# Filler matmuls on the tensor engine at the sparse steps of the attention pipeline, with one new semaphore

A Trainium2 kernel in raw Bass, reviewed for correctness before it was run.

## The reference

~~~python
import numpy as np
import jax
import jax.numpy as jnp
def _softmax(x, axis=-1):
    return jax.nn.softmax(x, axis=axis)
def _gelu(x):
    return jax.nn.gelu(x, approximate=True)
def _silu(x):
    return jax.nn.silu(x)
def _sigmoid(x):
    return jax.nn.sigmoid(x)
def _layernorm(x, axis=-1, eps=1e-05):
    m = jnp.mean(x, axis=axis, keepdims=True)
    v = jnp.var(x, axis=axis, keepdims=True)
    return (x - m) / jnp.sqrt(v + eps)
def _scatter_add(tgt, idx, src, axis=0):
    return tgt.at[idx].add(src)
def _segment_sum(src, seg, n):
    return jax.ops.segment_sum(src, seg, n)
kernel_name = 'mk_perceiver_d1_seqx_r4_72737c'
def setup_inputs(seed: int=0):
    np.random.seed(seed)
    _w = jnp.asarray
    def _rec_inputs():
        import jax
        import jax.numpy as jnp
        _rk = jax.random.key(seed)
        x = -0.0005207 + 1.001 * jax.random.normal(jax.random.fold_in(_rk, 1), (16, 64, 256), jnp.float32)
        _lenS = 64 - jax.random.randint(jax.random.fold_in(_rk, 7), (16,), 0, max(1, 64 // 4) + 1, jnp.int32)
        _lenS2 = 1601 - jax.random.randint(jax.random.fold_in(_rk, 8), (16,), 0, max(1, 1601 // 4) + 1, jnp.int32)
        _ctx_1024P = jax.random.normal(jax.random.fold_in(_rk, 11), (16, 16, 256), jnp.float32)
        _ctx_1024c = jax.random.dirichlet(jax.random.fold_in(_rk, 511), 0.3 * jnp.ones((16,), jnp.float32), (16, 1601))
        _ctx_1024t = jnp.einsum('bsk,bkd->bsd', _ctx_1024c, _ctx_1024P)
        _ctx_1024t = _ctx_1024t * jax.lax.rsqrt(jnp.mean(jnp.square(_ctx_1024t)) + 1e-12) * 0.953939
        ctx_1024 = -0.000514642 + 1.00011 * (_ctx_1024t + 0.3 * jax.random.normal(jax.random.fold_in(_rk, 611), (16, 1601, 256), jnp.float32))
        return (x, ctx_1024)
    x, ctx_1024 = _rec_inputs()
    def _L0_xattn_setup():
        import jax, jax.numpy as jnp
        import numpy as np
        import math
        B, S, D, H = (1, 512, 256, 16)
        DK = D // H
        DH = 64
        LOG_T_MIN = math.log(0.1)
        LOG_T_MAX = math.log(10.0)
        def _linear(x, W, b):
            return x @ W.T + b
        key = jax.random.key(seed)
        ks = jax.random.split(key, 20)
        p = 0.02
        return {'query': jax.random.normal(ks[0], (B, S, D), jnp.float32), 'key': jax.random.normal(ks[1], (B, S, D), jnp.float32), 'value': jax.random.normal(ks[2], (B, S, D), jnp.float32), 'Wq': jax.random.normal(ks[3], (D, D), jnp.float32) * p, 'bq': jax.random.normal(ks[4], (D,), jnp.float32) * p, 'Wk': jax.random.normal(ks[5], (D, D), jnp.float32) * p, 'bk': jax.random.normal(ks[6], (D,), jnp.float32) * p, 'Wv': jax.random.normal(ks[7], (D, D), jnp.float32) * p, 'bv': jax.random.normal(ks[8], (D,), jnp.float32) * p, 'Wo': jax.random.normal(ks[9], (D, D), jnp.float32) * p, 'bo': jax.random.normal(ks[10], (D,), jnp.float32) * p, 'w1': jax.random.normal(ks[11], (DH, 3), jnp.float32) * 0.3, 'b1': jax.random.normal(ks[12], (DH,), jnp.float32) * 0.1, 'w2': jax.random.normal(ks[13], (DH, DH), jnp.float32) * 0.1, 'b2': jax.random.normal(ks[14], (DH,), jnp.float32) * 0.1, 'w3': jax.random.normal(ks[15], (1, DH), jnp.float32) * 0.1, 'b3': jnp.full((1,), (LOG_T_MIN + LOG_T_MAX) / 2, jnp.float32)}
    _L0_xattn_all = _L0_xattn_setup()
    _L0_xattn_in = {k: v for k, v in _L0_xattn_all.items() if k in ('Wq', 'bq', 'Wk', 'bk', 'Wv', 'bv', 'Wo', 'bo', 'w1', 'b1', 'w2', 'b2', 'w3', 'b3')}
    del _L0_xattn_all
    def _L0_attn_setup():
        import jax, jax.numpy as jnp
        import numpy as np
        B, S, DIM, SDIM = (4, 1024, 256, 64)
        key = jax.random.key(seed)
        ks = jax.random.split(key, 10)
        def lin(k, din, dout):
            return jax.random.normal(k, (din, dout), jnp.float32) / np.float32(np.sqrt(din))
        return {'x': jax.random.normal(ks[0], (B, S, DIM), jnp.float32), 'ln_g': jnp.ones((DIM,), jnp.float32), 'ln_b': jnp.zeros((DIM,), jnp.float32), 'mix_w': jax.random.normal(ks[1], (DIM, 1, 3), jnp.float32) * 0.3, 'mix_b': jnp.zeros((DIM,), jnp.float32), 'Wi': lin(ks[2], DIM, DIM), 'bi': jnp.zeros((DIM,), jnp.float32), 'Wsin': lin(ks[3], DIM, SDIM), 'bsin': jnp.zeros((SDIM,), jnp.float32), 'Wd': lin(ks[4], DIM, SDIM), 'bd': jnp.zeros((SDIM,), jnp.float32), 'Wsel': lin(ks[5], DIM, SDIM), 'bsel': jnp.zeros((SDIM,), jnp.float32), 'Wso': lin(ks[6], SDIM, DIM), 'bso': jnp.zeros((DIM,), jnp.float32), 'Wg': lin(ks[7], DIM, DIM), 'bg': jnp.zeros((DIM,), jnp.float32), 'Wout': lin(ks[8], DIM, DIM), 'bout': jnp.zeros((DIM,), jnp.float32)}
    _L0_attn_all = _L0_attn_setup()
    _L0_attn_in = {k: v for k, v in _L0_attn_all.items() if k in ('ln_g', 'ln_b', 'mix_w', 'mix_b', 'Wi', 'bi', 'Wsin', 'bsin', 'Wd', 'bd', 'Wsel', 'bsel', 'Wso', 'bso', 'Wg', 'bg', 'Wout', 'bout')}
    del _L0_attn_all
    def _L0_ffn_setup():
        import jax, jax.numpy as jnp
        import numpy as np
        BLOCK = 16
        _GRID = jnp.array([0.0, 0.5, 1.0, 1.5, 2.0, 3.0, 4.0, 6.0], dtype=jnp.float32)
        _MID = jnp.array([0.25, 0.75, 1.25, 1.75, 2.5, 3.5, 5.0], dtype=jnp.float32)
        def fp4_quant_dequant(x):
            shape = x.shape
            xb = x.reshape(shape[:-1] + (shape[-1] // BLOCK, BLOCK))
            scale = jnp.max(jnp.abs(xb), axis=-1, keepdims=True) / 6.0
            scale = jnp.maximum(scale, jnp.float32(1e-12))
            xn = xb / scale
            idx = jnp.searchsorted(_MID, jnp.abs(xn))
            q = _GRID[idx] * jnp.sign(xn) * scale
            return q.reshape(shape)
        def fp4_linear(x, w):
            xq = fp4_quant_dequant(x)
            wq = fp4_quant_dequant(w)
            return jnp.einsum('bsk,nk->bsn', xq, wq)
        key = jax.random.key(seed)
        k1, k2, k3, k4 = jax.random.split(key, 4)
        H, I = (256, 704)
        x = jax.random.normal(k1, (4, 1024, H), dtype=jnp.float32)
        w_gate = jax.random.normal(k2, (I, H), dtype=jnp.float32) * 0.02
        w_up = jax.random.normal(k3, (I, H), dtype=jnp.float32) * 0.02
        w_down = jax.random.normal(k4, (H, I), dtype=jnp.float32) * 0.02
        return {'x': x, 'w_gate': w_gate, 'w_up': w_up, 'w_down': w_down}
    _L0_ffn_all = _L0_ffn_setup()
    _L0_ffn_in = {k: v for k, v in _L0_ffn_all.items() if k in ('w_gate', 'w_up', 'w_down')}
    del _L0_ffn_all
    return {'x': x, 'ctx_1024': ctx_1024, 'L0_xattn_Wq': _L0_xattn_in['Wq'], 'L0_xattn_bq': _L0_xattn_in['bq'], 'L0_xattn_Wk': _L0_xattn_in['Wk'], 'L0_xattn_bk': _L0_xattn_in['bk'], 'L0_xattn_Wv': _L0_xattn_in['Wv'], 'L0_xattn_bv': _L0_xattn_in['bv'], 'L0_xattn_Wo': _L0_xattn_in['Wo'], 'L0_xattn_bo': _L0_xattn_in['bo'], 'L0_xattn_w1': _L0_xattn_in['w1'], 'L0_xattn_b1': _L0_xattn_in['b1'], 'L0_xattn_w2': _L0_xattn_in['w2'], 'L0_xattn_b2': _L0_xattn_in['b2'], 'L0_xattn_w3': _L0_xattn_in['w3'], 'L0_xattn_b3': _L0_xattn_in['b3'], 'L0_attn_ln_g': _L0_attn_in['ln_g'], 'L0_attn_ln_b': _L0_attn_in['ln_b'], 'L0_attn_mix_w': _L0_attn_in['mix_w'], 'L0_attn_mix_b': _L0_attn_in['mix_b'], 'L0_attn_Wi': _L0_attn_in['Wi'], 'L0_attn_bi': _L0_attn_in['bi'], 'L0_attn_Wsin': _L0_attn_in['Wsin'], 'L0_attn_bsin': _L0_attn_in['bsin'], 'L0_attn_Wd': _L0_attn_in['Wd'], 'L0_attn_bd': _L0_attn_in['bd'], 'L0_attn_Wsel': _L0_attn_in['Wsel'], 'L0_attn_bsel': _L0_attn_in['bsel'], 'L0_attn_Wso': _L0_attn_in['Wso'], 'L0_attn_bso': _L0_attn_in['bso'], 'L0_attn_Wg': _L0_attn_in['Wg'], 'L0_attn_bg': _L0_attn_in['bg'], 'L0_attn_Wout': _L0_attn_in['Wout'], 'L0_attn_bout': _L0_attn_in['bout'], 'L0_ffn_w_gate': _L0_ffn_in['w_gate'], 'L0_ffn_w_up': _L0_ffn_in['w_up'], 'L0_ffn_w_down': _L0_ffn_in['w_down']}
def reference(x, ctx_1024, L0_xattn_Wq, L0_xattn_bq, L0_xattn_Wk, L0_xattn_bk, L0_xattn_Wv, L0_xattn_bv, L0_xattn_Wo, L0_xattn_bo, L0_xattn_w1, L0_xattn_b1, L0_xattn_w2, L0_xattn_b2, L0_xattn_w3, L0_xattn_b3, L0_attn_ln_g, L0_attn_ln_b, L0_attn_mix_w, L0_attn_mix_b, L0_attn_Wi, L0_attn_bi, L0_attn_Wsin, L0_attn_bsin, L0_attn_Wd, L0_attn_bd, L0_attn_Wsel, L0_attn_bsel, L0_attn_Wso, L0_attn_bso, L0_attn_Wg, L0_attn_bg, L0_attn_Wout, L0_attn_bout, L0_ffn_w_gate, L0_ffn_w_up, L0_ffn_w_down):
    import jax
    import jax.numpy as jnp
    def _L0_xattn_ref(query, key, value, Wq, bq, Wk, bk, Wv, bv, Wo, bo, w1, b1, w2, b2, w3, b3):
        import jax, jax.numpy as jnp
        import numpy as np
        import math
        B, S, D, H = (1, 512, 256, 16)
        DK = D // H
        DH = 64
        LOG_T_MIN = math.log(0.1)
        LOG_T_MAX = math.log(10.0)
        def _linear(x, W, b):
            return x @ W.T + b
        b, sq, d = query.shape
        sk = key.shape[1]
        h, dk = (H, DK)
        Q = _linear(query, Wq, bq).reshape(b, sq, h, dk).transpose(0, 2, 1, 3)
        K = _linear(key, Wk, bk).reshape(b, sk, h, dk).transpose(0, 2, 1, 3)
        V = _linear(value, Wv, bv).reshape(b, sk, h, dk).transpose(0, 2, 1, 3)
        qk = jnp.einsum('bhqd,bhkd->bhqk', Q, K)
        scores = qk / math.sqrt(dk)
        mean_sim = scores.mean(axis=(-2, -1))
        max_sim = scores.max(axis=-1).mean(axis=-1)
        probs = jax.nn.softmax(scores, axis=-1)
        entropy_proxy = jnp.var(probs, axis=-1, ddof=1).mean(axis=-1)
        feats = jnp.stack([mean_sim, max_sim, entropy_proxy], axis=-1)
        hidden = jax.nn.gelu(_linear(feats, w1, b1), approximate=False)
        hidden = jax.nn.gelu(_linear(hidden, w2, b2), approximate=False)
        log_t = jnp.clip(_linear(hidden, w3, b3), LOG_T_MIN, LOG_T_MAX)
        t = jnp.exp(log_t)[..., None]
        attn_scores = qk / (2.0 * t)
        attn = jax.nn.softmax(attn_scores, axis=-1)
        attn = jnp.nan_to_num(attn, nan=0.0)
        out = jnp.einsum('bhqk,bhkd->bhqd', attn, V)
        out = out.transpose(0, 2, 1, 3).reshape(b, sq, d)
        return _linear(out, Wo, bo)
    def _L0_attn_ref(x, ln_g, ln_b, mix_w, mix_b, Wi, bi, Wsin, bsin, Wd, bd, Wsel, bsel, Wso, bso, Wg, bg, Wout, bout):
        import jax, jax.numpy as jnp
        import numpy as np
        B, S, DIM, SDIM = (4, 1024, 256, 64)
        eps = 1e-05
        mu = jnp.mean(x, axis=-1, keepdims=True)
        var = jnp.mean(jnp.square(x - mu), axis=-1, keepdims=True)
        h = (x - mu) * jax.lax.rsqrt(var + eps) * ln_g + ln_b
        hc = jnp.transpose(h, (0, 2, 1))
        mixed = jax.lax.conv_general_dilated(hc, mix_w, window_strides=(1,), padding=[(1, 1)], dimension_numbers=('NCH', 'OIH', 'NCH'), feature_group_count=hc.shape[1])
        mixed = jnp.transpose(mixed + mix_b[None, :, None], (0, 2, 1))
        u = jnp.tanh(mixed @ Wi + bi)
        x_state = jnp.tanh(mixed @ Wsin + bsin)
        decay = jax.nn.sigmoid(mixed @ Wd + bd)
        select = jax.nn.sigmoid(mixed @ Wsel + bsel)
        def step(state, inp):
            dt, xt = inp
            state = dt * state + (1.0 - dt) * xt
            return (state, state)
        init = jnp.zeros((x.shape[0], x_state.shape[-1]), x.dtype)
        _, states = jax.lax.scan(step, init, (jnp.swapaxes(decay, 0, 1), jnp.swapaxes(x_state, 0, 1)))
        states = jnp.swapaxes(states, 0, 1)
        y = select * states @ Wso + bso
        g = jax.nn.sigmoid(mixed @ Wg + bg)
        out = (g * y + (1.0 - g) * u) @ Wout + bout
        return x + out
    def _L0_ffn_ref(x, w_gate, w_up, w_down):
        import jax, jax.numpy as jnp
        import numpy as np
        BLOCK = 16
        _GRID = jnp.array([0.0, 0.5, 1.0, 1.5, 2.0, 3.0, 4.0, 6.0], dtype=jnp.float32)
        _MID = jnp.array([0.25, 0.75, 1.25, 1.75, 2.5, 3.5, 5.0], dtype=jnp.float32)
        def fp4_quant_dequant(x):
            shape = x.shape
            xb = x.reshape(shape[:-1] + (shape[-1] // BLOCK, BLOCK))
            scale = jnp.max(jnp.abs(xb), axis=-1, keepdims=True) / 6.0
            scale = jnp.maximum(scale, jnp.float32(1e-12))
            xn = xb / scale
            idx = jnp.searchsorted(_MID, jnp.abs(xn))
            q = _GRID[idx] * jnp.sign(xn) * scale
            return q.reshape(shape)
        def fp4_linear(x, w):
            xq = fp4_quant_dequant(x)
            wq = fp4_quant_dequant(w)
            return jnp.einsum('bsk,nk->bsn', xq, wq)
        gate = fp4_linear(x, w_gate)
        y = fp4_linear(x, w_up)
        h = jax.nn.silu(gate) * y
        return fp4_linear(h, w_down)
    x = x + _L0_xattn_ref(_layernorm(x, axis=-1), ctx_1024, ctx_1024, L0_xattn_Wq, L0_xattn_bq, L0_xattn_Wk, L0_xattn_bk, L0_xattn_Wv, L0_xattn_bv, L0_xattn_Wo, L0_xattn_bo, L0_xattn_w1, L0_xattn_b1, L0_xattn_w2, L0_xattn_b2, L0_xattn_w3, L0_xattn_b3)
    x = x + _L0_attn_ref(_layernorm(x, axis=-1), L0_attn_ln_g, L0_attn_ln_b, L0_attn_mix_w, L0_attn_mix_b, L0_attn_Wi, L0_attn_bi, L0_attn_Wsin, L0_attn_bsin, L0_attn_Wd, L0_attn_bd, L0_attn_Wsel, L0_attn_bsel, L0_attn_Wso, L0_attn_bso, L0_attn_Wg, L0_attn_bg, L0_attn_Wout, L0_attn_bout)
    x = x + _L0_ffn_ref(_layernorm(x, axis=-1), L0_ffn_w_gate, L0_ffn_w_up, L0_ffn_w_down)
    return x
_drawn_inputs = setup_inputs
def setup_inputs(seed=0):
    import zlib
    import numpy as np
    out = dict(_drawn_inputs(seed))
    spreads = {'L0_attn_ln_g': (1.0, 0.588),
     'L0_attn_ln_b': (0.0, 0.549),
     'L0_attn_mix_b': (0.0, 0.374),
     'L0_attn_bi': (0.0, 0.435),
     'L0_attn_bsin': (0.0, 0.8),
     'L0_attn_bd': (0.0, 0.8),
     'L0_attn_bsel': (0.0, 0.8),
     'L0_attn_bso': (0.0, 0.308),
     'L0_attn_bg': (0.0, 0.8),
     'L0_attn_bout': (0.0, 0.1)}
    factors = {'L0_xattn_Wq': 8.0,
     'L0_xattn_bq': 8.0,
     'L0_xattn_Wk': 8.0,
     'L0_xattn_bk': 8.0,
     'L0_xattn_bv': 8.0,
     'L0_xattn_bo': 2.713,
     'L0_xattn_w1': 8.0,
     'L0_xattn_b1': 8.0,
     'L0_xattn_w2': 8.0,
     'L0_xattn_b2': 8.0,
     'L0_xattn_w3': 8.0,
     'L0_attn_Wd': 5.172,
     'L0_attn_Wsel': 5.677,
     'L0_ffn_w_gate': 3.433,
     'L0_ffn_w_up': 3.032,
     'L0_ffn_w_down': 2.986}
    for name, (base, spread) in spreads.items():
        noise = np.random.default_rng([zlib.crc32(name.encode()), seed]).standard_normal(out[name].shape)
        drawn = base * np.exp(spread * noise) if base else spread * noise
        out[name] = jnp.asarray(drawn.astype(out[name].dtype))
    for name, factor in factors.items():
        out[name] = (out[name] * factor).astype(out[name].dtype)
    return out
~~~

## The kernel before

This version passed the check below.

Parts that the change does not touch are left out, as marked.

~~~python
from contextlib import ExitStack
import concourse.bass as bass
from concourse import mybir
ALU = mybir.AluOpType
ACT = mybir.ActivationFunctionType
AX = mybir.AxisListType
F32 = mybir.dt.float32
F32R = mybir.dt.float32r
I32 = mybir.dt.int32
P = 128
B = 16
SQ = 64
D = 256
DB = D // P
NTOK = B * SQ
TILES = NTOK // P
H = 16
HD = D // H
SK = 1601
NPAIR = H // 2
PPB = NPAIR // DB
QT4 = H // 4
RT = P // PPB
CH = [(0, 400), (400, 400), (800, 400), (1200, 401)]
NCH = len(CH)
CW = max(w for _, w in CH)
KTILES = (SK + P - 1) // P
KLAST = SK - (KTILES - 1) * P
GW = 4 * P
S1U = NCH * NPAIR
VU = (KTILES + 1) // 2
S2U = VU * PPB
DH = 64
SD = 64
FF = 704
FT = (FF + P - 1) // P
FLAST = FF - (FT - 1) * P
FC = FF // 2
QB = 16
EPS = 1e-5
NPR = 5
VR = D + D // 2
NKF = 2
LOG_T_MAX = 2.302585092994046
LOG_T_MIN = -LOG_T_MAX
STEPS = S1U
HALF = P // 2
def before(u):
    return (u - 3, 0) if u >= 3 else ((S1U - 3, S1U - 2, S1U - 1)[(u + 1) % 3], 1)
PJ_PLAN = [(2, ("k", 4, 0)), (5, ("v", 4, 0)), (7, ("k", 5, 0)), (9, ("v", 5, 0)), (10, ("m",)), (12, ("k", 6, 0)),
           (14, ("v", 6, 0)), (17, ("k", 0, 1)), (19, ("v", 0, 1)), (21, ("k", 1, 1)), (23, ("v", 1, 1)),
           (25, ("k", 2, 1)), (27, ("v", 2, 1)), (29, ("k", 3, 1)), (31, ("v", 3, 1))]
N_M = sum(w[0] == "m" for _, w in PJ_PLAN)
N_OLD = sum(w[0] != "m" and w[-1] == 0 for _, w in PJ_PLAN)
N_NEW = len(PJ_PLAN) - N_M - N_OLD
CTX_AT = {3: (5, 0), 7: (6, 0), 10: (0, 1), 15: (1, 1), 20: (2, 1), 24: (3, 1), 28: (4, 1)}
UNTIL = [(lo + w - 1) // (2 * P) for lo, w in CH]
S2_AT = [14 + v for v in range(S2U)]
STATS_AT = [1, 3, 7, 9]
MLP_AT = {4: 0, 5: 1, 6: 2}
N_MLP = len(MLP_AT)
W_AT, GELU_AT, C_AT = 2, 5, 8
FIN_AT = [12, 13]
COL = {}
for _n, _w in [("bq", 2), ("bk", 2), ("bv", 2), ("b1", 1), ("b2", 1), ("b3", 1), ("ln_g", 2), ("ln_b", 2),
               ("mix_w", 6), ("mix_b", 2), ("bi", 2), ("bsin", 1), ("bd", 1), ("bsel", 1), ("bso", 2), ("bg", 2)]:
    COL[_n] = sum(w for _, w in COL.values()), _w
NCOL = sum(w for _, w in COL.values())
NCST = 4
QN = 10
WQ_CALLS = 6
WT_USES = 9
TL_USES = 15
NCONST, NLATE = 11 + 2 + 16, 8
SC_DIFF, SC_SUMS, SC_VAR, SC_CLIP, SC_N = 2, 5, 15, 16, 22
FIN_PV, FIN_N = 4, 8
SETUP_HALVES = 6
SETUP_MV = SETUP_LN = SETUP_HALVES + 2 * TILES
WQ_SLOT = {0: {6: 0, 12: 1, 18: 2, 24: 3}, 1: {10: 4, 16: 5}}
W_SLOT = {1: {12: 0, 14: 1, 16: 2, 18: 3, 21: 4, 24: 5}, 2: {12: 6, 14: 7, 16: 8}}
T_AT = {"wo": 15, "h_t": 21, "state": 24, "u": 26, "g": 28, "y": 30, "out": 32, "x_t": 41, "gate0": 43, "up0": 46,
        "gate1": 48, "up1": 51, "h_t0": 58, "h_t1": 60, "down": 62}
LN_AT = [17, 19, 34]
QUANT_AT = {LN_AT[2] + 1: (0, range(0, 3)), LN_AT[2] + 2: (0, range(3, 7)), LN_AT[2] + 3: (0, range(7, 10)),
            **{T_AT["up1"] + 2 + i: (1, range(2 * i, 2 * i + 2)) for i in range(5)}}
TD_STEPS = ["x1a", "x1", "bn2", "ag2", "xin", "bn3", "base", "ag3", "h0", "c1g0", "c1g1", "c2g0", "c2g1", "c3g0",
            "c3g1", "dec", "dec2", "drive", "selh", "zero", "scan", "ss", "gg", "y0", "y1", "zm", "zt", "x2a", "x2",
            "bn4", "ag4", "xn4", "gate0", "up0", "gate1", "up1", "outs"]
TD = {n: i for i, n in enumerate(TD_STEPS)}
TD_N = len(TD_STEPS)
TA_STEPS = ["ht0", "ht1", "xst", "dec", "sel", "u0", "u1", "g0", "g1", "xq", "th0", "th1", "hq0", "hq1"]
TA = {n: i for i, n in enumerate(TA_STEPS)}
TA_N = len(TA_STEPS)
class Slot:
    def __init__(self, it, r, b=None):
        self.it, self.r, self.b = it, r, b
        self.first = 1 if b is None else 0
        self.par = r % 2
        self.tail = b is None or b >= 3
    def lin(self, k, c=0):
# ... lines 101 to 109 left out
    def second(self, step, lag):
        at, s = (step - lag, self)
        if at < S2_AT[0]:
            at, s = STEPS + at, self.prev()
        return s, (S2_AT.index(at) if at in S2_AT else S2U)
    def td(self, name):
        return self.tile(TD_N, 1 if name is None else TD[name] + 2)
    def ta(self, name):
        return self.tile(TA_N, TA[name] + 1)
    def tl(self, use):
        return self.tile(TL_USES, use + 1)
    def qc(self, call):
        return self.tile(2 * QN, QN * (WQ_CALLS + call + 1))
# ... lines 123 to 126 left out
    def context_at(self, step):
        return step in CTX_AT and self.has(*((-1, B - 2) if CTX_AT[step][1] else (0, B - 1)))
    def place(self, w, off):
        return (self.par + off + w) % NKF
    def has(self, lo, hi):
        return self.b is None or lo <= self.b <= hi
    def pj(self, n):
# ... lines 134 to 145 left out
    def plan(self):
        got = []
        for step, what in PJ_PLAN:
            if what[0] == "m":
                ok = self.has(1, B)
            elif what[-1] == 0:
                ok = self.has(0, B - 1)
            else:
                ok = self.has(-1, B - 2)
            if ok:
                got.append((step, self.pj(len(got)), what))
        return got
def need(eng, sem, value):
    if isinstance(value, int) and value <= 0:
        return
    eng.wait_ge(sem, value)
def run(eng, slot):
    for b in (-1, 0, 1, 2):
        slot(Slot((b - 1) // 2, 1 + (b - 1) % 2, b))
    with eng.bass.Fori(0, B // 2 - 2, engines=(eng.engine,), hint_back_edge=True) as it:
        slot(Slot(it, 1))
        slot(Slot(it, 2))
    for b in range(B - 1, B + 3):
        slot(Slot((b - 1) // 2, 1 + (b - 1) % 2, b))
def build(nc, t, q_dram, out):
    ctx = ExitStack()
    with ctx:
        def sb(name, shape, dt=F32):
            return ctx.enter_context(nc.sbuf_tensor(name, shape, dt))
        def ps(name):
            return ctx.enter_context(nc.psum_tensor(name, [P, 512], F32))
        def sem(name):
            return ctx.enter_context(nc.semaphore(name))
# ... lines 179 to 202 left out
        cr = sb("cr", [P, NKF, 2, DB, 2 * P], F32R)
        kt = [sb(f"kt{i}", [P, DB, SK + 1]) for i in range(2)]
        vt = [sb(f"vt{i}", [P, KTILES * VR]) for i in range(2)]
        xs = xn = vt[0][:, 0:TILES * D].rearrange("p (a b) -> p a b", b=D)
# ... lines 207 to 209 left out
        def vhead(i, k, m, g, r, j):
            at = VR * k + 3 * HD * (4 * g + 2 * (r // 2) + j) + HD * (r % 2)
            return vt[i][0:m, at:at + 2 * HD]
        qbd = [sb(f"qbd{i}", [P, DB, P]) for i in range(2)]
        q2bd = sb("q2bd", [P, DB, P])
        sx = sb("sx", [P, DB, P])
        shrow = sb("shrow", [P, DB, P], F32R)
        ones_r = sb("ones_r", [P, P], F32R)
        ering = sb("ering", [P, 3, CW])
        pring = sb("pring", [P, NPR, GW])
# ... lines 220 to 247 left out
        mixt, ut, gt, zt, xqt = (part(DB * P).rearrange("p (a b) -> p a b", b=P) for _ in range(5))
        rows = part(2 * D).rearrange("p (a b) -> p a b", b=D)
        ht = part(DB * 2 * (SQ + 2)).rearrange("p (g b n) -> p g b n", g=DB, b=2)
        th = part(FC)
        hb = part(FF)
        qa = sb("qa", [P, 3 * D])
        hqt = qa[:, :].rearrange("p (a b) -> p a b", b=P)
        qm = sb("qm", [P, 3 * D])
        sdt = qm[0:SD, :].rearrange("p (a b) -> p a b", b=P)
        qs = sb("qs", [P, 3, 3 * D // QB])
        s1p = [ps(f"s1p{i}") for i in range(3)]
        s2p = [ps(f"s2p{i}") for i in range(2)]
        pvp = ps("pvp")
        pjp = ps("pjp")
        tlp = ps("tlp")
        consts_in = sem("consts_in")
        late_in = sem("late_in")
        xt_in = sem("xt_in")
        ctx_in = [sem(f"ctx_in{i}") for i in range(NKF)]
        ctx_hi, ctx_lo = sem("ctx_hi"), sem("ctx_lo")
        q_out = sem("q_out")
        q_in = [sem(f"q_in{i}") for i in range(2)]
        q_zero = sem("q_zero")
        ht_zero = sem("ht_zero")
        setup = sem("setup")
        setup_act = sem("setup_act")
        setup_pool = sem("setup_pool")
        setup_pe = sem("setup_pe")
        s1_full, s1_max, s1_exp, s1_sum = (sem(n) for n in ("s1_full", "s1_max", "s1_exp", "s1_sum"))
        pj_full, pj_free = sem("pj_full"), sem("pj_free")
        ks_ready = sem("ks_ready")
        mlp_full, mlp_free = sem("mlp_full"), sem("mlp_free")
        sc = sem("sc")
        w_ready, c_ready = (sem(n) for n in ("w_ready", "c_ready"))
        s2_full, s2_exp, pv_done = (sem(n) for n in ("s2_full", "s2_exp", "pv_done"))
        vt_ones = sem("vt_ones")
        fin_c = sem("fin_c")
        qc = sem("qc")
        tl_full = sem("tl_full")
        wt_full, wt_out = sem("wt_full"), sem("wt_out")
        td = sem("td")
        tg = sem("tg")
        ta = sem("ta")
        out_done = sem("out_done")
        def col(name, k=0, n=P):
            return cols[0:n, COL[name][0] + k:COL[name][0] + k + 1]
        block = ctx.enter_context(nc.Block())
        def span(start, size):
            return slice(start, start + size) if isinstance(start, int) else bass.ds(start, size)
        @block.sync
        def _(sp):
            def rowblocks(name):
                return t[name].rearrange("(c p) n -> p c n", p=P)
            sp.dma_start(xs[:, :, :], rowblocks("x")).then_inc(consts_in, 16)
            for w, n in ((wq, "wq"), (wk, "wk"), (wv, "wv")):
                sp.dma_start(w[:, :, :], rowblocks(n)).then_inc(consts_in, 16)
            for w, n in ((ident, "ident"), (blockmask, "blockmask"), (cols, "cols"),
                         (w2s, "w2"), (w3b, "w3b")):
                sp.dma_start(w[:, :], t[n]).then_inc(consts_in, 16)
            sp.dma_start(w1b[:, :, :], t["w1b"]).then_inc(consts_in, 16)
            sp.dma_start(cst[:, :], t["cst"][:, 0:NCST]).then_inc(consts_in, 16)
            head = t["cst"][:, NCST:NCST + QT4 * H].rearrange("p (g i h) -> p g i h", g=DB, i=2)
            for i in range(2):
                half = slice(HALF * i, HALF * i + HALF)
                sp.dma_start(hmask[half, :, :], head[half, :, i, :]).then_inc(consts_in, 16)
            order = t["wo"].rearrange("(g n a i e) d -> g i a e n d", g=DB, n=2, a=2, i=2)
            bias = t["cols"].rearrange("(n a i e) m -> i a e n m", n=2, a=2, i=2)
            for q in range(8):
                g, i, a = q // 4, q // 2 % 2, q % 2
                rows_ = slice(HD * q, HD * q + HD)
                lo = COL["bv"][0]
                sp.dma_start(wo[rows_, :, :], order[g, i, a, :, :, :]).then_inc(consts_in, 16)
# ... lines 320 to 325 left out
            for w in range(NKF):
                load_context(w, w, slice(0, 1))
            sp.wait_ge(setup_act, 8)
            sp.dma_start(q_dram.rearrange("(g p) n -> p g n", p=P), qt).then_inc(q_out, 16)
            sp.wait_ge(q_out, 16)
            def load_queries(par, start):
                src = q_dram[:, span(start, SQ)].rearrange("(g r d) n -> r d g n", g=DB, d=HD)
                for r in range(2 * PPB):
                    i = r % 2
                    sp.dma_start(qbd[par][HD * r:HD * r + HD, :, SQ * i:SQ * i + SQ], src[r, :, :, :]
                                 ).then_inc(q_in[par], 16)
            sp.wait_ge(q_zero, 1)
            load_queries(0, 0)
            def slot(s):
                if s.tail and s.r == 1:
                    need(sp, wt_out, WT_USES)
                    need(sp, td, s.td(None))
                    sp.dma_start(xt[:, :], t["x"][span(s.tile(P), P), :]).then_inc(xt_in, 16)
                for w in range(VU):
                    if s.b is None or -1 <= s.b <= B - 2:
                        if w == 1 and s.has(0, B - 2):
                            if s.has(1, B):
                                need(sp, sc, s.lin(SC_N, 0))
                            load_queries(1 - s.par, s.lin(SQ, SQ))
                        if s.b != -1 or w >= NKF:
                            need(sp, ctx_lo, s.lin(VU, VU + w - 1))
                            load_context(w, s.place(w, 1), span(s.lin(1, 1), 1))
                    if w == VU - 2 and s.tail and s.r == 2:
                        need(sp, td, s.td("outs"))
                        sp.dma_start(out[span(s.tile(P), P), :], outs[:, :]).then_inc(out_done, 16)
# ... lines 356 to 362 left out
                if s.b == 2:
                    sp.wait_ge(wt_out, WT_USES)
                    sp.dma_start(rows[:, :, :], t["rows"]).then_inc(out_done, 16)
            run(sp, slot)
            sp.wait_ge(out_done, 16 * TILES + 16)
        @block.tensor
        def _(pe):
            pe.wait_ge(consts_in, 16 * NCONST)
            banks = [s1p[0], s1p[1], s1p[2], s2p[0]]
            for k in range(4):
                g, half = k % 2, k // 2
                pe.wait_ge(setup, SETUP_LN + 4 * (half + 1))
                for j in range(4):
                    mm = nc.tensor.transpose(banks[k][:, P * j:P * j + P], xn[:, 4 * half + j, P * g:P * g + P],
                                             ident[:, :])
                mm.then_inc(setup_pe, 1)
            for k in range(4):
                g, half = k % 2, k // 2
                pe.wait_ge(setup_act, 4)
                for d in range(DB):
                    mm = nc.tensor.matmul(banks[k][:, :], wq[:, d, P * g:P * g + P],
                                          xnt[:, d, 512 * half:512 * half + 512], start=(d == 0), stop=(d == DB - 1))
                mm.then_inc(setup_pe, 1)
            pe.wait_ge(setup_act, 8)
            pe.wait_ge(setup, SETUP_LN + TILES + 4)
            def project(s, use, what):
                need(pe, pj_free, use)
                if what[0] == "m":
                    need(pe, sc, s.lin(SC_N, 0))
                    for g in range(DB):
                        mm = nc.tensor.matmul(pjp[:, P * g:P * g + P], sx[:, g, :], ident[:, :], start=True, stop=True)
                    mm.then_inc(pj_full, 1)
                    return
# ... lines 396 to 399 left out
                if what[0] == "k":
                    n = 2 * P if w < VU - 1 else KLAST + KLAST % 2
                    for g in range(DB):
                        for cp, wp, d in parts:
                            mm = nc.tensor.matmul(pjp[:, 2 * P * g:2 * P * g + n], wkv[:, 0, wp, d, P * g:P * g + P],
                                                  c[:, cp, d, 0:n], start=(cp + wp + d == 0),
                                                  stop=((cp, d) == (1, 1)))
                else:
                    for j in range(min(2, KTILES - 2 * w)):
                        m = P if 2 * w + j < KTILES - 1 else KLAST
                        for cp, wp, d in parts:
                            mm = nc.tensor.matmul(pjp[0:m, D * j:D * j + D], c[:, cp, d, P * j:P * j + m],
                                                  wkv[:, 1, wp, d, :], start=(cp + wp + d == 0),
                                                  stop=((cp, d) == (1, 1)))
                mm.then_inc(pj_full, 1)
            def temperature(s, n):
                need(pe, mlp_free, s.lin(N_MLP, n - N_MLP))
                if n == 0:
                    need(pe, sc, s.lin(SC_N, SC_VAR - SC_N))
                    if s.tail:
                        need(pe, td, s.td(None if s.r == 1 else "x2a"))
                    if s.has(3, 3):
                        pe.wait_ge(wt_out, WT_USES)
                    if s.b == 2:
                        pe.wait_ge(wt_out, len(W_SLOT[1]))
                    for f in range(3):
                        mm = nc.tensor.matmul(tlp[0:DH, 0:H], w1m[:, f, :], fm[:, f, :, :].rearrange("p i h -> p (i h)"),
                                              start=(f == 0), stop=(f == 2))
                elif n == 1:
                    mm = nc.tensor.matmul(tlp[:, 0:H], w2s[:, :], hid[:, 0, :], start=True, stop=True)
                else:
                    mm = nc.tensor.matmul(tlp[:, 0:H], w3b[:, :], hid[:, 1, :], start=True, stop=True)
                mm.then_inc(mlp_full, 1)
            def scores(s, u):
                c, p = u // NPAIR, u % NPAIR
                g, r = p // PPB, p % PPB
                lo, w = CH[c]
                if u == 0:
                    need(pe, q_in[s.par], s.q32(0))
                if u == (NCH - 1) * NPAIR:
                    need(pe, ks_ready, s.lin(1, 1))
                was, back = before(u)
                need(pe, s1_exp, s.lin(S1U, was + 1 - S1U * back))
                w += c == NCH - 1
                rows = slice(RT * r, RT * r + RT)
                nc.tensor.matmul(s1p[u % 3][:, 0:w], qbd[s.par][rows, g, :], kt[s.par][rows, g, lo:lo + w],
                                 start=True, stop=True).then_inc(s1_full, 1)
            def unit2(v):
                k = 2 * (v // PPB)
                return k, (S2_AT[v] + 2) % PPB, [min(P, SK - P * (k + i)) for i in range(min(2, KTILES - k))]
            def scores2(s, units):
                for v in units:
                    k, r, ms = unit2(v)
                    rows = slice(RT * r, RT * r + RT)
                    if v == 0:
                        need(pe, pj_free, s.after(("m",)))
                    need(pe, s2_exp, s.lin(S2U, v - 1 - S2U))
                    n = len(ms)
                    nc.tensor.matmul(s2p[v % 2][0:ms[0], 0:DB * P * n], ones_r[rows, 0:ms[0]],
                                     shrow[rows, :, :].unsqueeze(1).to_broadcast([RT, n, DB, P]),
                                     start=True, stop=False, skip_group_check=True)
                for i in range(len(unit2(units[0])[2])):
                    for g in range(DB):
                        for v in units:
                            k, r, ms = unit2(v)
                            rows = slice(RT * r, RT * r + RT)
                            lo = P * (k + i)
                            at = P * (DB * i + g)
                            mm = nc.tensor.matmul(s2p[v % 2][0:ms[i], at:at + P],
                                                  kt[1 - s.par][rows, g, lo:lo + ms[i]], q2bd[rows, g, :],
                                                  start=False, stop=True, skip_group_check=True)
                            if i == len(ms) - 1 and g == DB - 1:
                                mm.then_inc(s2_full, 1)
            def values(s, v):
                k, r, ms = unit2(v)
                if v == 0:
                    need(pe, vt_ones, 2)
                    need(pe, fin_c, s.lin(FIN_N, FIN_PV - 2 * FIN_N))
                need(pe, s2_exp, s.lin(S2U, v + 1 - S2U))
                for i in range(len(ms)):
                    for g in range(DB):
                        for j in range(2):
                            q = 2 * g + j
                            at = P * (DB * i + g) + SQ * j
                            mm = nc.tensor.matmul(pvp[32 * q:32 * q + 32, SQ * r:SQ * r + SQ],
                                                  vhead(1 - s.par, k + i, ms[i], g, r, j),
                                                  pring[0:ms[i], v % NPR, at:at + SQ],
                                                  start=(v == 0 and i == 0), stop=(k + i == KTILES - 1),
                                                  skip_group_check=True)
                mm.then_inc(pv_done, 1)
            def weights(s, use):
# ... lines 491 to 493 left out
                if use < 6:
# ... lines 495 to 498 left out
                    for d in range(DB):
                        for j in range(2):
                            mm = nc.tensor.transpose(tlp[:, 2 * P * d + P * j:2 * P * d + P * j + P],
                                                     raw[:, 2 * k + j, P * d:P * d + P], ident[:, :])
                else:
# ... lines 504 to 506 left out
                    for j in range(2):
                        m = min(P, FF - P * (2 * k + j))
                        for d in range(DB):
                            mm = nc.tensor.transpose(tlp[0:m, D * j + P * d:D * j + P * d + P],
                                                     down_raw[:, d, P * (2 * k + j):P * (2 * k + j) + m], ident[:, :])
                mm.then_inc(wt_full, 1)
            def tail(s, pos):
                def blocks(w, rhs):
                    for g in range(DB):
                        for d in range(DB):
                            last = nc.tensor.matmul(tlp[:, P * g:P * g + P], w[:, d, P * g:P * g + P], rhs[:, d, :],
                                                    start=(d == 0), stop=(d == DB - 1))
                    return last
                if pos == T_AT["wo"]:
                    need(pe, fin_c, s.lin(FIN_N, -FIN_N))
                    pe.wait_ge(wt_out, WT_USES)
                    need(pe, td, s.td(None))
                    if s.has(1, B):
                        need(pe, mlp_free, s.lin(N_MLP, 0))
                    for g in range(DB):
                        mm = nc.tensor.matmul(tlp[:, 0:D], attnt[:, g, :], wo[:, g, :], start=(g == 0),
                                              stop=(g == DB - 1))
                elif pos == T_AT["h_t"]:
                    need(pe, td, s.td("h0"))
                    for g in range(DB):
                        mm = nc.tensor.transpose(tlp[:, P * g:P * g + P], h0[:, P * g:P * g + P], ident[:, :])
                elif pos == T_AT["state"]:
                    need(pe, td, s.td("c3g1"))
                    need(pe, ta, s.ta("ht1"))
                    for k in range(3):
                        for d in range(DB):
                            mm = nc.tensor.matmul(tlp[0:SD, P * k:P * k + P], wst[:, k, d, :], mixt[:, d, :],
                                                  start=(d == 0), stop=(d == DB - 1))
                elif pos == T_AT["u"]:
# ... lines 541 to 545 left out
                elif pos == T_AT["y"]:
                    need(pe, ta, s.ta("g1"))
                    need(pe, td, s.td("ss"))
                    for g in range(DB):
                        mm = nc.tensor.matmul(tlp[:, P * g:P * g + P], wso[:, P * g:P * g + P], sdt[:, 5, :],
                                              start=True, stop=True)
                elif pos == T_AT["out"]:
                    need(pe, td, s.td("zt"))
                    for g in range(DB):
                        mm = nc.tensor.matmul(tlp[:, 0:D], zt[:, g, :], wout[:, g, :], start=(g == 0),
                                              stop=(g == DB - 1))
                elif pos == T_AT["x_t"]:
                    need(pe, qc, s.qc(0))
                    if s.has(1, B):
                        need(pe, mlp_free, s.lin(N_MLP, 0))
                    for g in range(DB):
                        mm = nc.tensor.transpose(tlp[:, P * g:P * g + P], xn4[:, P * g:P * g + P], ident[:, :])
                elif pos in (T_AT["gate0"], T_AT["gate1"]):
                    c = 0 if pos == T_AT["gate0"] else 1
# ... lines 565 to 568 left out
                    for d in range(DB):
                        mm = nc.tensor.matmul(tlp[:, 0:FC], xqt[:, d, :], gate_t[:, d, FC * c:FC * c + FC],
                                              start=(d == 0), stop=(d == DB - 1))
                elif pos in (T_AT["up0"], T_AT["up1"]):
                    c = 0 if pos == T_AT["up0"] else 1
                    need(pe, td, s.td(("gate0", "gate1")[c]))
                    for d in range(DB):
                        mm = nc.tensor.matmul(tlp[:, 0:FC], xqt[:, d, :], up_t[:, d, FC * c:FC * c + FC],
                                              start=(d == 0), stop=(d == DB - 1))
                elif pos in (T_AT["h_t0"], T_AT["h_t1"]):
                    c = 0 if pos == T_AT["h_t0"] else 1
                    if c == 0:
                        need(pe, qc, s.qc(1))
                    else:
                        need(pe, ta, s.ta("hq0"))
                    for j in range(4 if c == 0 else 2):
                        k = 4 * c + j
                        m = P if k < FT - 1 else FLAST
                        mm = nc.tensor.transpose(tlp[0:m, P * j:P * j + P], hb[:, P * k:P * k + m], ident[:, :])
                elif pos == T_AT["down"]:
                    need(pe, ta, s.ta("hq1"))
                    for k in range(FT):
                        m = P if k < FT - 1 else FLAST
                        mm = nc.tensor.matmul(tlp[:, 0:D], hqt[0:m, k, :], down_t[0:m, k, :], start=(k == 0),
                                              stop=(k == FT - 1))
                else:
                    return
                mm.then_inc(tl_full, 1)
            def slot(s):
                plan = {step: (use, what) for step, use, what in s.plan()}
                for step in range(STEPS):
                    if step % 2 == 0:
                        if s.has(0, B - 1):
                            scores(s, step)
                            scores(s, step + 1)
                        s_, v = s.second(step, 0)
                        if s_.has(1, B) and v < S2U:
                            scores2(s_, (v, v + 1))
                        if step in MLP_AT and s.has(1, B):
                            temperature(s, MLP_AT[step])
                        s_, v = s.second(step, 2)
                        if s_.has(1, B) and v < S2U:
                            values(s_, v)
                            values(s_, v + 1)
                    if step in plan:
                        project(s, *plan[step])
                    if step % 2 == 1 and step in MLP_AT and s.has(1, B):
                        temperature(s, MLP_AT[step])
                    if s.b in W_SLOT and step in W_SLOT[s.b]:
                        weights(s, W_SLOT[s.b][step])
                    if s.tail:
                        tail(s, step + STEPS * (s.r - 1))
            run(pe, slot)
        @block.scalar
        def _(act):
            banks = [s1p[0], s1p[1], s1p[2], s2p[0]]
            for k in range(4):
                g, half = k % 2, k // 2
                act.wait_ge(setup_pe, k + 1)
                nc.scalar.activation(xnt[:, g, 512 * half:512 * half + 512], banks[k][:, :],
                                     ACT.Identity).then_inc(setup_act, 1)
            act.wait_ge(setup, SETUP_HALVES)
            for k in range(4):
                g, half = k % 2, k // 2
                act.wait_ge(setup_pe, 4 + k + 1)
                nc.scalar.activation(qt[:, g, 512 * half:512 * half + 512], banks[k][:, :], ACT.Identity,
                                     bias=halves[:, 4 + g:5 + g], scale=0.25).then_inc(setup_act, 1)
            def project(s, use, what):
                if what[0] == "v":
                    return
                need(act, pj_full, use + 1)
                if what[0] == "m":
                    nc.scalar.activation(shrow[:, :, :].rearrange("p a b -> p (a b)"), pjp[:, 0:DB * P],
                                         ACT.Identity).then_inc(pj_free, 1)
                    return
# ... lines 644 to 648 left out
                for g in range(DB):
                    mm = nc.scalar.activation(kt[(s.par + off) % 2][:, g, lo:lo + m], pjp[:, 2 * P * g:2 * P * g + m],
                                              ACT.Identity, bias=col("bk", g), accum_out=ksum[:, g, w:w + 1])
                mm.then_inc(pj_free, 1)
# ... lines 653 to 656 left out
            def split_context(s, w, off):
                need(act, ctx_in[s.place(w, off)], s.loads(w, off))
                if w < NKF:
                    need(act, pj_full, s.after(("v", VU + w - NKF, 0)) if s.has(0, B) else 0)
                elif ("v", w - NKF, off) in [what for _, _, what in s.plan()]:
                    need(act, pj_full, s.after(("v", w - NKF, off)))
# ... lines 663 to 666 left out
            def exp1(s, u):
# ... lines 668 to 672 left out
                nc.scalar.activation(ering[:, u % 3, 0:w], s1p[u % 3][:, 0:w], ACT.Exp,
                                     bias=negm[s.par][:, p, c:c + 1]).then_inc(s1_exp, 1)
            def exp2(s, v):
                k = v // PPB
                m, n = (P, GW) if k < VU - 1 else (KLAST, GW // 2)
                need(act, s2_full, s.lin(S2U, v + 1 - S2U))
                last = v - NPR if v >= NPR else S2U - 1 - (S2U - 1 - v) % NPR - S2U
                need(act, pv_done, s.lin(S2U, last + 1 - S2U))
                nc.scalar.activation(pring[0:m, v % NPR, 0:n], s2p[v % 2][0:m, 0:n], ACT.Exp).then_inc(s2_exp, 1)
            def weights(use):
                act.wait_ge(wt_full, use + 1)
                if use < 6:
                    dst = (gate_t, up_t)[use // 3]
                    lo = 2 * P * (use % 3)
                    w = min(2 * P, FF - lo)
                    nc.scalar.activation(dst[:, :, lo:lo + w],
                                         tlp[:, :].rearrange("p (d n) -> p d n", d=DB)[:, :, 0:w],
                                         ACT.Identity).then_inc(wt_out, 1)
# ... lines 691 to 737 left out
            def slot(s):
                plan = {step: (use, what) for step, use, what in s.plan()}
                for step in range(STEPS):
                    if s.has(1, B) and step == W_AT:
                        need(act, sc, s.lin(SC_N, SC_DIFF - SC_N))
                        nc.scalar.activation(st[:, 1, :, :], st[:, 0, :, :], ACT.Exp).then_inc(w_ready, 1)
                    if s.has(1, B) and step == GELU_AT + 1:
                        gelu(s, 1)
                    if s.has(1, B) and step == C_AT:
                        need(act, sc, s.lin(SC_N, SC_CLIP - SC_N))
                        nc.scalar.activation(lt[:, 2, :], lt[:, 1, :], ACT.Exp, scale=-1.0).then_inc(c_ready, 1)
                    s_, v = s.second(step, 1)
                    if s_.has(1, B) and v < S2U:
                        exp2(s_, v)
                    s_, u = s.unit(step, 1)
                    if s_.has(0, B - 1):
                        exp1(s_, u)
                    s_, at = s.unit(step, 1)
                    uses = {step_: (use, what) for step_, use, what in s_.plan() if what[0] in ("k", "m")}
                    if at in uses:
                        project(s_, *uses[at])
                    if s.context_at(step):
                        split_context(s, *CTX_AT[step])
# ... lines 761 to 768 left out
        def _(pool):
# ... lines 770 to 776 left out
            def slot(s):
                for step in range(STEPS):
# ... lines 779 to 785 left out
                    if s.tail and pos in LN_AT:
# ... lines 787 to 790 left out
                        need(pool, tg, s.tile(6, 2 * n + 1))
# ... lines 792 to 795 left out
        def _(dve):
            class Chain:
                def __init__(self, sem_, base):
                    self.sem, self.base, self.n = sem_, base, 0
                def __call__(self, ins, wait=True):
                    ins.then_inc(self.sem, 1)
                    self.n += 1
# ... lines 803 to 884 left out
            def maxima(s, u):
# ... lines 886 to 890 left out
                nc.vector.tensor_reduce(negm[s.par][:, p, ch:ch + 1], s1p[u % 3][:, 0:w], AX.X, ALU.max,
                                        negate=True).then_inc(s1_max, 1)
            def sums(s, u):
                ch, p = u // NPAIR, u % NPAIR
# ... lines 895 to 997 left out
            def tail(s, pos):
                def chain(first):
                    return Chain(td, s.tile(TD_N, TD[first] + 1))
                if pos == T_AT["wo"] + 1:
                    need(dve, tl_full, s.tl(0))
                    need(dve, xt_in, s.tile(16, 16))
                    need(dve, out_done, s.tile(16, 16))
# ... lines 1005 to 1010 left out
                elif pos == LN_AT[0] + 1:
                    need(dve, tg, s.tile(6, 2))
# ... lines 1013 to 1018 left out
                elif pos == LN_AT[1] + 1:
                    need(dve, tg, s.tile(6, 4))
# ... lines 1021 to 1073 left out
                elif pos == LN_AT[2] + 1:
                    need(dve, tg, s.tile(6, 6))
# ... lines 1076 to 1095 left out
                if pos in QUANT_AT:
# ... lines 1097 to 1100 left out
                    quantize(blocks16(v[:, :]), v.shape[1] // QB, s.tile(2 * QN, QN * (WQ_CALLS + call)), ops)
# ... lines 1102 to 1133 left out
def kernel(**inputs):
# ... lines 1135 to 1139 left out
    t = {n: nc.dram_tensor(f"in_{n}", a.shape, mybir.dt.from_np(a.dtype), kind="ExternalInput").ap()
         for n, a in arrays.items()}
    q_dram = nc.dram_tensor("q_dram", (D, NTOK), F32, kind="Internal").ap()
    out = nc.dram_tensor("out_y", (NTOK, D), F32, kind="ExternalOutput").ap()
# ... lines 1144 to 1189 left out
~~~

## The change

The change gives the tensor engine extra work at steps where it would otherwise wait, so that its clock stays up through the hand-over between second passes. At steps 2 and 4 it issues eight full-array matmuls of `ones_r` against `shrow` into the unused upper half of the `pvp` bank. At steps 10 and 12 it issues pairs of 32-row matmuls on row groups that the neighbouring scores leave free, first into `pvp` and then into the idle `s2p` banks. The new semaphore `filled` holds the first second-pass score matmul of a batch back until the fillers have landed; no filler result is ever read.

~~~diff
--- before.py
+++ after.py
@@ -60,8 +60,9 @@
 MLP_AT = {4: 0, 5: 1, 6: 2}
 N_MLP = len(MLP_AT)
 W_AT, GELU_AT, C_AT = 2, 5, 8
 FIN_AT = [12, 13]
+FILL_AT, FILL_ROWS_AT, N_FILL = (2, 4), (10, 12), 8
 COL = {}
 for _n, _w in [("bq", 2), ("bk", 2), ("bv", 2), ("b1", 1), ("b2", 1), ("b3", 1), ("ln_g", 2), ("ln_b", 2),
                ("mix_w", 6), ("mix_b", 2), ("bi", 2), ("bsin", 1), ("bd", 1), ("bsel", 1), ("bso", 2), ("bg", 2)]:
     COL[_n] = sum(w for _, w in COL.values()), _w
@@ -281,8 +282,9 @@
         w_ready, c_ready = (sem(n) for n in ("w_ready", "c_ready"))
         s2_full, s2_exp, pv_done = (sem(n) for n in ("s2_full", "s2_exp", "pv_done"))
         vt_ones = sem("vt_ones")
         fin_c = sem("fin_c")
+        filled = sem("filled")
         qc = sem("qc")
         tl_full = sem("tl_full")
         wt_full, wt_out = sem("wt_full"), sem("wt_out")
         td = sem("td")
@@ -446,14 +448,31 @@
                                  start=True, stop=True).then_inc(s1_full, 1)
             def unit2(v):
                 k = 2 * (v // PPB)
                 return k, (S2_AT[v] + 2) % PPB, [min(P, SK - P * (k + i)) for i in range(min(2, KTILES - k))]
-            def scores2(s, units):
+            def fill():
+                for _ in range(N_FILL):
+                    nc.tensor.matmul(pvp[:, DB * P:2 * DB * P], ones_r[:, :], shrow[:, :, :], start=False, stop=True,
+                                     skip_group_check=True)
+            def fill_rows(s, u):
+                if u == FILL_ROWS_AT[-1]:
+                    need(pe, s2_exp, s.lin(S2U, -S2U))
+                for i in range(2):
+                    r = (u + 2 + (i if u == FILL_ROWS_AT[-1] else 0)) % PPB
+                    rows = slice(RT * r, RT * r + RT)
+                    dst = s2p[i][:, 0:DB * P] if u == FILL_ROWS_AT[-1] else pvp[:, DB * P:2 * DB * P]
+                    nc.tensor.matmul(dst, qbd[s.par][rows, 0, :], kt[s.par][rows, 0, 0:DB * P],
+                                     start=u == FILL_ROWS_AT[-1], stop=True, skip_group_check=True).then_inc(filled, 1)
+            def scores2(s, units, fills=False):
                 for v in units:
                     k, r, ms = unit2(v)
+                    if fills and v % 2 == 1:
+                        fill()
                     rows = slice(RT * r, RT * r + RT)
                     if v == 0:
                         need(pe, pj_free, s.after(("m",)))
+                    if v == 0 and s.has(2, B - 1):
+                        need(pe, filled, s.lin(4, -4))
                     need(pe, s2_exp, s.lin(S2U, v - 1 - S2U))
                     n = len(ms)
                     nc.tensor.matmul(s2p[v % 2][0:ms[0], 0:DB * P * n], ones_r[rows, 0:ms[0]],
                                      shrow[rows, :, :].unsqueeze(1).to_broadcast([RT, n, DB, P]),
@@ -600,11 +619,13 @@
                     if step % 2 == 0:
                         if s.has(0, B - 1):
                             scores(s, step)
                             scores(s, step + 1)
+                            if step in FILL_ROWS_AT and s.has(2, B - 1):
+                                fill_rows(s, step)
                         s_, v = s.second(step, 0)
                         if s_.has(1, B) and v < S2U:
-                            scores2(s_, (v, v + 1))
+                            scores2(s_, (v, v + 1), step in FILL_AT)
                         if step in MLP_AT and s.has(1, B):
                             temperature(s, MLP_AT[step])
                         s_, v = s.second(step, 2)
                         if s_.has(1, B) and v < S2U:
~~~

## The check

The check is the build for the chip, then a run in the instruction-level simulator with its race detector on. The run must end, and the outputs must be finite and agree with the reference within bounds. The ways it can end:

A. it passes
B. a data race: two accesses to the same memory (SBUF, PSUM or DRAM) that nothing orders, a PSUM bank conflict among them
C. a semaphore race: a wait that different increments can meet, or an increment or clear that is not ordered with a wait and can change what the wait sees
D. deadlock or hang: instructions wait on each other for ever, whether the build finds the cycle, the simulator stops, or the run times out
E. NaN or inf turns up in an output or on the way
F. wrong values: finite, but they differ from the reference by more than the check allows
G. a read of memory that was never written or still holds another tile's data, or an access out of bounds
H. the build refuses the kernel: no space, an operand or instruction that the hardware rules do not allow, or a check of the builder such as low-precision accumulation
I. the chip stops the program with an error

## The review, before the run

Constants: `PPB`=4, `RT`=32, `S2U`=28, `STEPS`=32, and `S2_AT` runs 14..41. The wait formulas imply `lin(k, c)` = k·b + c.

**`pvp` contents.** `values` writes columns `SQ * r` to `SQ * r + SQ` with r ≤ 3, so 0..255. Both fillers write `pvp[:, DB * P:2 * DB * P]`, columns 256..511.
- No filler on `pvp` uses `start=True`: `start=u == FILL_ROWS_AT[-1]` is false at step 10. By the Trainium skill's PSUM page, `first_mm` clears written-bits over the bank and the quadrants written. A start here would have destroyed open sums; none occurs.
- The v=0 `values` matmuls start on all four quadrants. That clears the bits of 256..511, so the first filler overwrites and later ones add. The old code already needs this for r=1..3.
- The first filler runs in slot 2, after slot 1's v=0 start. The sums stay finite.

**`pvp` as a bank.** DVE finalises at steps 12 and 13, after `pv_done`.
- Fillers at steps 2 and 4 fall in the middle of the previous slot's accumulation (v=18..21). They come after its v=0 wait on `fin_c`.
- The step-10 filler is issued before `values(26)` and `values(27)` of that step, so the last `pv_done` increment follows it in PE order.
- At step 12 the target is `s2p`, not `pvp`. No filler meets the DVE read.

**`s2p` at step 12.** Its only steady-state reader is ACT's `exp2`.
- `need(pe, s2_exp, s.lin(S2U, -S2U))` asks for 28(b−1), every exponential of the preceding second pass. `values(27)` at step 10 already required that count, so it adds no new cycle.
- The next writer is v=0 at step 14, with `start=True` over all 512 columns. Filler values cannot survive.

**Row groups.** This deserves the least trust. The Trainium skill's PSUM page warns that different row tiles must not write one bank at once.
- Step 12 fillers use r=2 into `s2p[0]` and r=3 into `s2p[1]`; v=0 and v=1 use r=0 and r=1. These are disjoint groups on the same banks, hence `filled`. The wait at v=0 precedes both writes.
- On `pvp`, step 10 uses r=0 twice. Its neighbours `values(24..27)` contract 65 rows from partition 0, and `fill()` uses all 128. All overlap row group 0, so PE order covers them. The existing `down` group already mixes 128-row and 64-row matmuls in one bank without a wait.

**`filled` counts.** Two increments at step 10 and two at step 12, in slots 2..15. Before v=0 of slot b the total is 4(b−1), exactly `s.lin(4, -4)`: 4 at b=2, 56 at b=15. Increment and wait share the guard `has(2, B - 1)`. Each wait needs every increment issued so far, and the next ones follow it on the same engine. The 12 loop slots, 3..14, fit the formula.

**Operands.**
- `shrow`: ACT rewrites it only after `pj_full` of the "m" projection at step 10, after the fillers at 2 and 4. All its rows and columns have been read before.
- `kt[s.par]` columns 0..255: written in the previous slot and read by scores since u=0. They are rewritten next slot after step 17 behind `pj_full`. ACT's writes to this buffer in the current slot start at column 1024.
- `qbd[s.par]`: `q_in` was awaited at u=0, and DMA loads only the other parity this slot. The next overwrite waits on `sc`, whose chain depends on later PE work.

**Shapes and dtypes.** 32×128 against 32×256 gives [128, 256], the same kind as `scores`. `ones_r` with `shrow` is F32R on both sides, as in `scores2`; a 2-D output for a multi-dimensional moving operand is used there too. About 43 semaphores, below the 256 on the core, of which some are reserved.

**Numerics.** No filler result reaches a reader. Hidden DVE lines could read `pvp` past column 255, but those columns were never written before this change and the old version passed.

Chances: A 0.88, B 0.05, C 0.01, D 0.01, E 0.01, F 0.01, G 0.01, H 0.01, I 0.01.
Forecast: A.

## The result

The version passed the check. It also gave the right result on a Trainium2 chip.

## An earlier try

An earlier version of this change deadlocked:

~~~text
DeadlockException: Deadlock detected!
simulate(): machine quiescent with 34 timeline(s) still parked — deadlock:
  core 0 I-1652: parked on DeviceAcquire { device: Engine { engine: PE, component: WAIT_STAGE }, role: OTHER, parts: DeviceParts { mask: 65535, mode: 0 } }
  core 0 I-1652: parked on SemWait { wait: SyncWait { sync_type: semaphore, id: 129, ant_name: Some("s2_exp"), wait_mode: sem_ge_imm, wait_value: Some(56), wait_reg: None }, receive_overhead_ns: 29 }
  core 0 I-1653: parked on DeviceAcquire { device: Engine { engine: PE, component: WAIT_STAGE }, role: OTHER, parts: DeviceParts { mask: 65535, mode: 0 } }
  core 0 I-1655: parked on DeviceAcquire { device: Engine { engine: PE, component: WAIT_STAGE }, role: OTHER, parts: DeviceParts { mask: 65535, mode: 0 } }
  core 0 I-174: parked on SemWait { wait: SyncWait { sync_type: semaphore, id: 106, ant_name: Some("ctx_lo"), wait_mode: sem_ge_imm, wait_value: Some(23), wait_reg: None }, receive_overhead_ns: 0 }
  core 0 I-5760: parked on DeviceAcquire { device: Engine { engine: Activation, component: WAIT_STAGE }, role: OTHER, parts: DeviceParts { mask: 65535, mode: 0 } }
[cut]
~~~

From that version to this one:

~~~diff
--- before.py
+++ after.py
@@ -277,18 +277,19 @@
         s1_full, s1_max, s1_exp, s1_sum = (sem(n) for n in ("s1_full", "s1_max", "s1_exp", "s1_sum"))
         pj_full, pj_free = sem("pj_full"), sem("pj_free")
         ks_ready = sem("ks_ready")
         mlp_full, mlp_free = sem("mlp_full"), sem("mlp_free")
         sc = sem("sc")
         w_ready, c_ready = (sem(n) for n in ("w_ready", "c_ready"))
         s2_full, s2_exp, pv_done = (sem(n) for n in ("s2_full", "s2_exp", "pv_done"))
         vt_ones = sem("vt_ones")
         fin_c = sem("fin_c")
+        filled = sem("filled")
         qc = sem("qc")
         tl_full = sem("tl_full")
         wt_full, wt_out = sem("wt_full"), sem("wt_out")
         td = sem("td")
         tg = sem("tg")
         ta = sem("ta")
         out_done = sem("out_done")
         def col(name, k=0, n=P):
             return cols[0:n, COL[name][0] + k:COL[name][0] + k + 1]
@@ -448,33 +449,35 @@
             def unit2(v):
                 k = 2 * (v // PPB)
                 return k, (S2_AT[v] + 2) % PPB, [min(P, SK - P * (k + i)) for i in range(min(2, KTILES - k))]
             def fill():
                 for _ in range(N_FILL):
                     nc.tensor.matmul(pvp[:, DB * P:2 * DB * P], ones_r[:, :], shrow[:, :, :], start=False, stop=True,
                                      skip_group_check=True)
             def fill_rows(s, u):
                 if u == FILL_ROWS_AT[-1]:
-                    need(pe, s2_exp, s.lin(S2U, 0))
+                    need(pe, s2_exp, s.lin(S2U, -S2U))
                 for i in range(2):
                     r = (u + 2 + (i if u == FILL_ROWS_AT[-1] else 0)) % PPB
                     rows = slice(RT * r, RT * r + RT)
                     dst = s2p[i][:, 0:DB * P] if u == FILL_ROWS_AT[-1] else pvp[:, DB * P:2 * DB * P]
                     nc.tensor.matmul(dst, qbd[s.par][rows, 0, :], kt[s.par][rows, 0, 0:DB * P],
-                                     start=u == FILL_ROWS_AT[-1], stop=True, skip_group_check=True)
+                                     start=u == FILL_ROWS_AT[-1], stop=True, skip_group_check=True).then_inc(filled, 1)
             def scores2(s, units, fills=False):
                 for v in units:
                     k, r, ms = unit2(v)
                     if fills and v % 2 == 1:
                         fill()
                     rows = slice(RT * r, RT * r + RT)
                     if v == 0:
                         need(pe, pj_free, s.after(("m",)))
+                    if v == 0 and s.has(2, B - 1):
+                        need(pe, filled, s.lin(4, -4))
                     need(pe, s2_exp, s.lin(S2U, v - 1 - S2U))
                     n = len(ms)
                     nc.tensor.matmul(s2p[v % 2][0:ms[0], 0:DB * P * n], ones_r[rows, 0:ms[0]],
                                      shrow[rows, :, :].unsqueeze(1).to_broadcast([RT, n, DB, P]),
                                      start=True, stop=False, skip_group_check=True)
                 for i in range(len(unit2(units[0])[2])):
                     for g in range(DB):
                         for v in units:
                             k, r, ms = unit2(v)
~~~

## Why

Throughout, `s.lin(k, c)` is read as k·b + c for slot b. Its body is left out, but the printed waits and the dump's values 56 and 23 fit this reading. `S2_AT` is 14..41, so a second pass has v=0..17 at steps 14..31 of slot b and v=18..27 at steps 0..9 of slot b+1.

**The wait before the step-12 fillers.** The earlier try decides this place. Code order on PE in slot 2 is `fill_rows` at step 12 first, then `scores2` with v=0 at step 14.
- The old line `need(pe, s2_exp, s.lin(S2U, 0))` gave 28·2 = 56. By step 12 only slot 1's pass exists, which is 28 exponentials. Numbers 29 to 56 belong to slot 2's pass, whose first scores PE issues at step 14.
- PE waited on ACT's `exp2`, and `exp2` waits on `s2_full` from PE code behind the waiter. The dump shows `wait_value: Some(56)` on `s2_exp`. It also shows SP parked on `ctx_lo` at 23, which is 7·2 + 7 + 3 − 1, so slot 2, w=3.
- The new line `need(pe, s2_exp, s.lin(S2U, -S2U))` asks for 28 there. `values(27)` at step 10 of the same slot already waits for 28(b−1) + 27 + 1 − 28, the same number. The wait therefore adds no cycle, and it still puts ACT's last read of both `s2p` banks before the fillers.

**`s2p` between fillers and v=0.** The step-12 fillers use row groups 2 and 3; v=0 and v=1 use 0 and 1, on the same two banks. `filled` rises by four per slot in slots 2..15, and `need(pe, filled, s.lin(4, -4))` asks for 4(b−1): 4 at b=2, 56 at b=15. All the increments it needs stand before the wait in PE order, so this self-wait ends. v=0 and v=1 then each start with `start=True` over the 512 columns of their bank, so filler values are gone.

**`pvp` sums.** `values` uses columns 0..255, the fillers 256..511. Fillers into `pvp` have `start` false. With `start=True` there, the written-bits of the whole bank would be cleared in the middle of a sum, and later `values` matmuls would overwrite instead of add (not run).

**`pvp` against DVE.** The step-10 fillers are issued before `values(26)` and `values(27)`, so the last `pv_done` covers them. The step-12 fillers go to `s2p`. Put into `pvp`, they could meet the DVE read of that bank (not run; the DVE lines are left out).

**Operands.**
- `shrow` is rewritten after the "m" projection's `pj_full`, which follows the fillers at steps 2 and 4 in PE order.
- `qbd[s.par]` is read again by scores from step 14 on, and `kt[s.par]` columns 0..255 are read again by the next slot's second pass. Whatever held the overwrites behind those reads also holds them behind the fillers.

**Not settled.** The repair changed the wait and added `filled` together. The first try stopped before v=0 of slot 2, so no run shows whether `filled` is needed. No timing is shown, so whether the fillers help is open.

## On a chip

The Trainium skill's PSUM page says that different row tiles writing one bank and quadrant at once raise an error or give silently wrong sums; nothing shown tells whether the simulator models this. The chip run gave the right result, but no run without `filled` is shown, so that result does not prove the hazard real at step 12. That the step-10 fillers and `values`, both starting at row group 0, cannot overlap in time is an inference from the code.

## The review in hindsight

The forecast of a pass was right. The deciding step was the one with numbers: the review worked out that the new `s2_exp` wait "asks for 28(b−1)" and that "`values(27)` at step 10 already required that count". That comparison separates this version from the earlier try, where the same line asked for 28b and hung.

The review put its least trust in the row groups. It closed them with the `r` values and the `filled` count; neither run contradicts this, though neither isolates it.

One step was thin. For `qbd` it said the overwrite waits on `sc`, "whose chain depends on later PE work", without a line for that chain, most of which is left out. A firmer closure was in view: scores from step 14 on read the same `qbd[s.par]`, later in PE order than the fillers, so the existing protection covers both.

## What to carry to other kernels

When an added instruction waits on a counter, work out the count for the first slot that runs it, and check that no increment it needs depends on work issued after it on the waiting engine. A pass that straddles two slots makes an error of one full pass easy; an existing wait on the same semaphore, shortly before it on the same engine, that asks for the same value is good evidence that the new one adds no deadlock. Whether it orders the right accesses is a separate check. For filler matmuls in a shared PSUM bank, check the `start` flag against open sums, check whether any writer of the bank, not only the ones just before and after, uses another row tile with no wait or drain in between, and check whether another engine can access the bank meanwhile.
